# A change to a kernel

A Trainium2 kernel in raw Bass. Each change is traced through the code before it is run; then its result is given, and at the end why.

## The inputs

The reference program's inputs, by name, type and shape:

~~~text
x: float32 [4, 256, 128]
ctx_1024: float32 [4, 1601, 128]
fside_BxSxS2_0: float32 [4, 256, 1601]
mask_Bx1x1xS2_ff0: float32 [4, 1, 1, 1601]
L0_attn_Wqkv: float32 [384, 128]
L0_attn_Wo: float32 [128, 128]
L0_xattn_Wq: float32 [4, 128, 16, 64]
L0_xattn_Wk: float32 [4, 128, 16, 64]
L0_xattn_Wv: float32 [4, 128, 16, 64]
L0_xattn_Wo: float32 [4, 16, 64, 128]
L0_xattn_Wth: float32 [4, 1, 32]
L0_xattn_bth: float32 [4, 32]
L0_xattn_Wto: float32 [4, 32, 1]
L0_xattn_bto: float32 [4, 1]
L0_xattn_Wf1: float32 [4, 128, 512]
L0_xattn_bf1: float32 [4, 512]
L0_xattn_Wf2: float32 [4, 512, 128]
L0_xattn_bf2: float32 [4, 128]
L0_ffn_Wg: float32 [8, 128]
L0_ffn_W1: float32 [8, 256, 128]
L0_ffn_W2: float32 [8, 128, 256]
L0_ffn_W3: float32 [8, 256, 128]
~~~

## The kernel

This version passes the check below. Parts that the changes do not touch are left out, as marked.

~~~python
from contextlib import ExitStack
import concourse.bass as bass
from concourse import mybir
F32 = mybir.dt.float32
F32R = mybir.dt.float32r
ALU = mybir.AluOpType
ACT = mybir.ActivationFunctionType
P = 128
B, S, D, T = 4, 256, 128, 1601
FT = S // P
L, HEADS, HD, HID = 4, 16, 64, 32
STEPS = L * B
PAIRS = HEADS // 2
UNITS = HEADS * FT
TT = -(-T // P)
LAST = T - (TT - 1) * P
TE = T + T % 2
TG = 4
CUT = 1024
FILT, FB = 512, 4
SH, SHD, GH = 16, 8, 4
SG = SH // GH
E, EH, CAP = 8, 256, 128
TOK = B * S
# ... lines 25 to 55 stand in the diff
    if name in ("OT", "Y"):
        return p - 1, 1 - parity
    return p, parity
# ... lines 59 to 66 stand in the diff
            return ctx.enter_context(nc.sbuf_tensor(name, shape, F32))
        def sem(name):
            return ctx.enter_context(nc.semaphore(name))
# ... lines 70 to 78 stand in the diff
        maskb = sb("maskb", [P, T])
        relu = sb("relu", [P, 2, FT, T])
        nb_next = sb("nb_next", [P, FT, T])
        nb_cur = sb("nb_cur", [P, FT, T])
        ctxT = sb("ctxT", [P, 2, 2, TE])
# ... lines 84 to 90 stand in the diff
        wf2 = sb("wf2", [P, FB, D])
# ... lines 92 to 97 stand in the diff
        qk_sb = sb("qk_sb", [P, 2, 2, 2, S])
        nmA = sb("nmA", [P, 4])
        nm = sb("nm", [P, 4])
# ... lines 101 to 103 left out
        OT = sb("OT", [P, 4, P])
        hT = sb("hT", [P, FB, S])
# ... lines 106 to 112 left out
        (const_ld, coef_ld, x_ld, xT_ld, out_st) = sems("const_ld", "coef_ld", "x_ld", "xT_ld", "out_st")
        (dist_ld, gate_ld, sa_ri, mo_n, carried) = sems("dist_ld", "gate_ld", "sa_ri", "mo_n", "carried")
        w_ld = sems("w_ld0", "w_ld1")
        (mask_ld, ctxT_ld, ctxN_ld, ffn_ld) = sems("mask_ld", "ctxT_ld", "ctxN_ld", "ffn_ld")
        (ctxT_high, ctxT_split, qk_high, x_kept) = sems("ctxT_high", "ctxT_split", "qk_high", "x_kept")
        exp_ld = sems("expert_ld0", "expert_ld1")
        (half_set, coef_neg, nmask_done, nb_copied, dve_chain, var_ready, std_ready, x_written,
         xn_done) = sems("half_set", "coef_neg", "nmask_done", "nb_copied", "dve_chain", "var_ready",
                         "std_ready", "x_written", "xn_done")
        (scores, scored, exped, turned, turn_copied, on_done, rinv_done, mm, mm_copied,
         relu_done, term_done) = sems("scores", "scored", "exped", "turned", "turn_copied",
                                      "on_done", "rinv_done", "mm", "mm_copied", "relu_done", "term_done")
        (sa_qkv, sa_rope, sa_turned, sa_qkT, sa_qm, sa_scores, sa_scored, sa_exp, sa_pT, sa_pTc,
         sa_pv, sa_on, sa_oT, sa_oTc, sa_y) = sems(
            "sa_qkv", "sa_rope", "sa_turned", "sa_qkT", "sa_qm", "sa_scores", "sa_scored", "sa_exp", "sa_pT",
            "sa_pTc", "sa_pv", "sa_on", "sa_oT", "sa_oTc", "sa_y")
        (mo_x, mo_xT, mo_xTc, mo_sc, mo_scc, mo_max, mo_e, mo_w, mo_wT, mo_wTc, mo_h, mo_sil, mo_g, mo_y,
# ... lines 130 to 145 stand in the diff
        v_sa = flatT[:, 1536:1792].rearrange("p (a b) -> p a b", a=2)
        qkT = flatT[:, 1792:2304].rearrange("p (a b) -> p a b", a=2)
        o_sa = flatT[:, 2304:2560].rearrange("p (a b) -> p a b", a=2)
        oT_sa = flatT[:, 2560:2816]
        qm = flatV[:, 0:1024].rearrange("p (a b) -> p a b", a=GH)
# ... lines 151 to 157 left out
        flatD = dist[:, :, :, :].rearrange("p a b c -> p (a b c)")
# ... lines 159 to 175 left out
        tick = sb("tick", [P, 1])
        wT = sb("wT", [P, TILES, E])
        x_tiles = d["x"].rearrange("b (t p) d -> b p t d", p=P)
        f_tiles = d["fside"].rearrange("b (t p) k -> b p t k", p=P)
        def tiles_of(g):
            return range(4 * g, min(4 * g + 4, TT))
        def rows_of(t):
            return P if t < TT - 1 else LAST
        block = ctx.enter_context(nc.Block())
        def apart(eng):
            eng.sem_inc(carried, 1)
        @block.sync
        def _(sp):
            sp.sem_inc(scored, 2)
            sp.sem_inc(turned, 2 * TG)
            sp.sem_inc(turn_copied, 2)
# ... lines 192 to 200 stand in the diff
            sp.dma_start(dist[:, 0], f_tiles[0]).then_inc(dist_ld, 16)
# ... lines 202 to 209 stand in the diff
            sp.dma_start(dist[:, 1], f_tiles[1]).then_inc(dist_ld, 16)
            for p in range(2):
# ... lines 212 to 248 stand in the diff
            for e in range(2):
                sp.dma_start(wexp[:, e], d["wexp"][e]).then_inc(exp_ld[e], 16)
# ... lines 251 to 255 left out
            sp.wait_ge(out_st, 16)
            sp.wait_ge(ctxT_ld, 16 * (STEPS + 1))
# ... lines 258 to 264 stand in the diff
            nc.gpsimd.memset(half[:], 0.5).then_inc(half_set, 1)
            pool.wait_ge(half_set, 1)
            def root(n, width):
                pool.wait_ge(var_ready, n + 1)
                nc.gpsimd.tensor_tensor(sd[:, 0:width], vv[:, 0:width], half[:, 0:width], ALU.pow
                                        ).then_inc(std_ready, 1)
            def split_ctxT(s, parity):
                high, low = ctxT[:, parity, 0, 0:T], ctxT[:, parity, 1, 0:T]
# ... lines 273 to 275 left out
                nc.gpsimd.tensor_tensor(low.bitcast(F32R), ctxT_in[:], high, ALU.subtract).then_inc(ctxT_split, 1)
            with pool.Fori(0, B) as n:
                root(n, FT)
            root(B, FT)
            split_ctxT(0, 0)
            with pool.Fori(0, STEPS) as s:
                pool.wait_ge(scores, 2 * UNITS * s + 2)
                split_ctxT(s + 1, (s + 1) % 2)
                for i in range(NORMS):
                    root(B + 1 + NORMS * s + i, FT)
            for n in range(3):
                root(B + 1 + NORMS * STEPS + n, TILES)
        @block.tensor
        def _(pe):
            mat = nc.tensor.matmul
            def turn(out, in_, k=P):
                return nc.tensor.transpose(out, in_, ident[0:k, 0:k])
            pe.wait_ge(const_ld, 16 * 7)
# ... lines 294 to 300 stand in the diff
                    for ft in range(FT):
                        last = turn(psum[:, 6, (2 * a + ft) * P:(2 * a + ft + 1) * P], qkr[:, ft, a * D:(a + 1) * D])
                last.then_inc(sa_turned, 1)
                with pe.Fori(0, SG) as g:
                    group = b * SG + g
                    for h in range(GH):
                        pe.wait_ge(sa_qm, GH * group + h + 1)
                        mat(psum[:, h, 0:P], qm[:, h, 0:P], qkT[:, 1, 0:P], start=True, stop=True)
                        mat(psum[:, h, P:3 * P], qm[:, h, P:2 * P], qkT[:, 1, :], start=True, stop=True
                            ).then_inc(sa_scores, 1)
                    for h in range(GH):
# ... lines 312 to 314 left out
                        for c in range(3):
                            last = turn(psum[:, 4 + h % 2, c * P:(c + 1) * P], s_sa[:, h, c * P:(c + 1) * P])
                        last.then_inc(sa_pT, 1)
                    pe.wait_ge(sa_pTc, GH * group + GH)
                    for h in range(GH):
                        vs = [v_sa[:, ft, bass.ds(g * (GH * SHD) + h * SHD, SHD)] for ft in range(FT)]
                        o = [psum[:, 7, (a * GH + h) * SHD:(a * GH + h + 1) * SHD] for a in range(2)]
                        mat(o[0], pT_sa[:, h, 0:P], vs[0], start=True, stop=True)
                        mat(o[1], pT_sa[:, h, P:2 * P], vs[0], start=True, stop=False)
                        last = mat(o[1], pT_sa[:, h, 2 * P:3 * P], vs[1], start=False, stop=True)
                    last.then_inc(sa_pv, 1)
                pe.wait_ge(sa_on, (b + 1) * SG)
                for ft in range(FT):
                    last = turn(psum[:, 6, ft * P:(ft + 1) * P], o_sa[:, ft, :])
# ... lines 329 to 342 stand in the diff
                    pe.wait_ge(w_ld[parity], 16 * (s * (PAIRS // 2) + p // 2 + 1))
                    last = mat(ps[:, 0:S], wpair[:, parity, 0, :], xnT[:, 0], start=True, stop=True)
# ... lines 345 to 379 stand in the diff
                        z = min(a + 512, hi)
                        for part, (qp, cp) in enumerate(((1, 0), (0, 1), (0, 0))):
                            last = mat(psum[:, 2 * c + i, 0:z - a],
                                       qk_sb[:, parity, qp, k // 2, (k % 2) * P:(k % 2 + 1) * P].bitcast(F32R),
                                       ctxT[:, of_step, cp, a:z].bitcast(F32R),
                                       start=(part == 0), stop=(part == 2))
                    last.then_inc(scores, 1)
            def unit_turn(s, u, k, groups):
                n = s * UNITS + u
                for g in groups:
                    if g == 0:
                        pe.wait_ge(exped, n + 1)
                    pe.wait_ge(turn_copied, TG * n + g + 1)
                    for i, t in enumerate(tiles_of(g)):
# ... lines 394 to 446 stand in the diff
            pe.wait_ge(mo_xTc, 1)
            pe.wait_ge(gate_ld, 16)
            for c in range(2):
                last = mat(psum[0:E, 2 + c, :], wgT, x2T[:, c * 512:(c + 1) * 512], start=True, stop=True)
# ... lines 451 to 482 left out
        def _(act):
            fun = nc.scalar.activation
            def bias_relu(n, buf, slot, first):
                act.wait_ge(term_done, n + 1)
                fun(relu[:, buf], slot, ACT.Relu, bias=coef[:, 1, bass.ds(n, 1)],
                    scale=coef[:, 0, bass.ds(n, 1)]).then_inc(relu_done, 1)
            act.wait_ge(coef_ld, 16 * 4)
            act.wait_ge(dist_ld, 16)
            with act.Fori(0, B * SG) as group:
# ... lines 492 to 500 left out
                for h in range(GH):
                    act.wait_ge(sa_pT, GH * group + h + 1)
                    fun(pT_sa[:, h, :], psum[:, 4 + h % 2, 0:3 * P], ACT.Copy).then_inc(sa_pTc, 1)
            def unit_exp(s, u, k):
                n = s * UNITS + u
# ... lines 506 to 508 left out
            def unit_copy(s, u, k, groups):
                n = s * UNITS + u
                for g in groups:
                    act.wait_ge(turned, TG * (n + 2) + g + 1)
                    if g == 0:
                        act.wait_ge(on_done, n + 3)
                    ts = tiles_of(g)
                    m = rows_of(ts[-1])
                    fun(probT[0:m, k % 2, ts[0]:ts[-1] + 1, :],
# ... lines 518 to 536 stand in the diff
                act.wait_ge(mo_h, i + 1)
                if i >= 2:
                    act.wait_ge(mo_g, i - 1)
                fun(sil[:, i % 2, 0:512], psum[:, 2 * (i % 2), :], ACT.Silu).then_inc(mo_sil, 1)
        @block.vector
        def _(dve):
            v = nc.vector
            chain = {"base": 0, "n": 0}
            def link(ins):
                chain["n"] += 1
                ins.then_inc(dve_chain, 1)
                dve.wait_ge(dve_chain, chain["base"] + chain["n"])
            def norm(n, src, width, before, after, out, done):
                for t in range(width):
                    last = v.bn_stats(bn[:, t, :], src(t))
                link(last)
                apart(dve)
                for t in range(width):
                    last = v.bn_aggr(mv[:, t, :], bn[:, t, :])
                link(last)
                v.tensor_scalar(vv[:, 0:width], mv[:, 0:width, 1], before, None, ALU.add).then_inc(var_ready, 1)
                dve.wait_ge(std_ready, n + 1)
                link(v.tensor_scalar(rs[:, 0:width], sd[:, 0:width], after, None, ALU.add))
                link(v.reciprocal(rs[:, 0:width], rs[:, 0:width]))
                for t in range(width):
                    last = v.tensor_scalar(out(t), src(t), mv[:, t, 0:1], rs[:, t:t + 1], ALU.subtract, ALU.mult)
                last.then_inc(done, 1)
            def bias_term(n, buf, first, tiles=range(FT), out=nb_next):
                if 0 in tiles:
                    dve.wait_ge(relu_done, n + 1)
                    dve.wait_ge(term_done, n + 2)
# ... lines 568 to 572 left out
                if FT - 1 in tiles:
                    last.then_inc(term_done, 1)
# ... lines 575 to 578 left out
            dve.wait_ge(mask_ld, 16)
            for ft in range(FT):
                last = v.tensor_scalar(nb_next[:, ft, :], maskb[:], -1.0, nbto[:, 0:1], ALU.mult, ALU.add)
            last.then_inc(nmask_done, 1)
            dve.wait_ge(nmask_done, 1)
            dve.wait_ge(const_ld, 16 * 7)
            setup = chain["n"]
            with dve.Fori(0, B) as b:
                chain["base"], chain["n"] = setup + b * CHAIN_SA, 0
                dve.wait_ge(sa_qkv, FT * (b + 1))
                for ft in range(FT):
                    ps = psum[:, 6 + ft, 0:2 * D]
# ... lines 591 to 596 left out
                v.tensor_tensor(qkr, rot1, rot2, ALU.add).then_inc(sa_rope, 1)
# ... lines 598 to 600 left out
                with dve.Fori(0, SG) as g:
# ... lines 602 to 605 left out
                    for h in range(GH):
                        dve.wait_ge(sa_scores, GH * group + h + 1)
                        for a, (lo, hi) in enumerate(((0, P), (P, 3 * P))):
                            apart(dve)
                            v.tensor_tensor_reduce(out=s_sa[:, h, lo:hi], in0=psum[:, h, lo:hi],
                                                   in1=cmask[:, lo:hi], scale=1.0, scalar=BIG, op0=ALU.add,
# ... lines 612 to 617 left out
                    v.tensor_tensor(o_sa[:, :, bass.ds(g * GH * SHD, GH * SHD)].rearrange("p a (h c) -> p a h c", c=SHD),
                                    psum[:, 7, 0:2 * GH * SHD].rearrange("p (a h c) -> p a h c", a=2, c=SHD),
                                    ri_sa[:].rearrange("p a (h o) -> p a h o", o=1).to_broadcast([P, 2, GH, SHD]),
                                    ALU.mult).then_inc(sa_on, 1)
                dve.wait_ge(sa_oT, b + 1)
# ... lines 623 to 635 stand in the diff
                elif kind in ("Q", "Q0"):
                    for h in range(2):
                        k = slice(h * HD, (h + 1) * HD)
                        last = v.tensor_scalar(q_sb[k, h, :], ps[k, 0:S], -float(HD) ** -0.5, None, ALU.mult)
# ... lines 640 to 660 stand in the diff
                for c, (lo, hi) in enumerate(((0, CUT), (CUT, T))):
                    dve.wait_ge(scores, 2 * n + c + 1)
                    if c == 1:
                        dve.wait_ge(scored, 2 * n + 3)
                    apart(dve)
                    v.tensor_tensor_reduce(
                        out=prob[:, k % 2, lo:hi],
# ... lines 668 to 693 stand in the diff
                                      parity if k >= 2 else 1 - parity)
                        elif name:
                            copy(name, s, base + off, 6 + (odd + off) % 2, *pair_of(name, p, parity))
                        off += 1 if name else 0
                    bias_term(*term, [1], out)
            chain["base"], chain["n"] = after_sa, 0
            dve.wait_ge(x_written, B)
            v.tensor_copy(x_sa[:], xs[:]).then_inc(x_kept, 1)
# ... lines 702 to 748 stand in the diff
            link(v.tensor_tensor(acc.rearrange("p t d -> p (t d)"), x2.rearrange("p t d -> p (t d)"),
                                 x_sa[:].rearrange("p b t d -> p (b t d)"), ALU.add))
            norm(first + 1, lambda t: acc[:, t, :], TILES, 1e-5, 0.0, lambda t: x2[:, t, :], mo_x)
            dve.wait_ge(mo_x, 1)
            link(v.tensor_copy(acc, x2))
            dve.wait_ge(mo_xT, 1)
            v.tensor_copy(x2T, psum[:, 0:2, :].rearrange("p a b -> p (a b)")).then_inc(mo_xTc, 1)
            dve.wait_ge(mo_sc, 1)
            v.tensor_copy(sc8, psum[0:E, 2:4, :].rearrange("p a b -> p (a b)"))
            link(v.tensor_copy(work, psum[0:E, 2:4, :].rearrange("p a b -> p (a b)")))
            for r in range(CAP // 8):
                link(v.max(top8[:], work))
                if r == 0:
                    v.tensor_scalar(sm8[:, 0:1], top8[:, 0:1], -1.0, None, ALU.mult).then_inc(mo_max, 1)
                    v.memset(tick[:], 0.0).then_inc(mo_scc, 1)
# ... lines 764 to 769 left out
            v.tensor_scalar(w8, w8, sm8[:, 2:3], None, ALU.mult).then_inc(mo_w, 1)
            def gate(i):
# ... lines 772 to 775 left out
                v.tensor_tensor(gat[:, hh, c * 512:(c + 1) * 512], sil[:, i % 2, 0:512],
                                psum[:, 2 * (i % 2) + 1, :], ALU.mult).then_inc(mo_g, 1)
            for e in range(E):
# ... lines 779 to 785 left out
                for c in range(2):
                    dve.wait_ge(mo_y, 2 * e + c + 1)
                    for i in range(4):
                        t = 4 * c + i
                        last = v.scalar_tensor_tensor(out=acc[:, t, :], in0=psum[:, 4 + c, i * P:(i + 1) * P],
                                                      scalar=wT[:, t, e:e + 1], in1=acc[:, t, :],
                                                      op0=ALU.mult, op1=ALU.add)
                    last.then_inc(mo_acc, 1)
            dve.wait_ge(mo_acc, 2 * E)
            norm(first + 2, lambda t: acc[:, t, :], TILES, 1e-5, 0.0, lambda t: yout[:, t, :], out_ready)
def kernel(**inputs):
# ... lines 797 to 803 left out
    by_pair = lambda w: w.reshape(L, D, PAIRS, P).transpose(0, 2, 1, 3)
    turned = lambda w: w.reshape(L, D, PAIRS, P).transpose(0, 2, 3, 1)
    wo_apart = np.zeros((L, PAIRS, 2, HD, 2, D), np.float32)
# ... lines 807 to 813 stand in the diff
    freq = np.exp(-np.float32(np.log(10000.0)) * np.arange(0, SHD, 2, dtype=np.float32) / np.float32(SHD))
    angle = np.repeat(pos[:, None] * freq[None, :].astype(np.float32), 2, axis=1)
    sign = np.tile(np.array([-1.0, 1.0], np.float32), SHD // 2)
    wide = lambda a: np.tile(a.astype(np.float32), (1, 2 * SH)).reshape(FT, P, 2 * D).transpose(1, 0, 2)
    upper = np.where(np.arange(P)[None, :] > np.arange(P)[:, None], 1e30, 0.0).astype(np.float32)
    cmask = np.concatenate([upper, np.zeros((P, P), np.float32), upper], axis=1)
    hmask = np.where(np.arange(P)[:, None] // SHD == np.arange(SH)[None, :], -float(SHD) ** -0.5, 0.0)
    arrays = {
        "x": x, "xT": x.transpose(0, 2, 1), "fside": f("fside_BxSxS2_0"),
        "mask": f("mask_Bx1x1xS2_ff0").reshape(B, 1, T), "ctxT": ctx.transpose(0, 2, 1), "ctx": ctx,
        "wqkvT": f("L0_attn_Wqkv").T, "woT": f("L0_attn_Wo").T,
        "wpair": wpair.reshape(L * PAIRS, P, 5, P),
        "wth": f("L0_xattn_Wth").reshape(L, HID)[steps].reshape(1, -1),
        "bth": f("L0_xattn_bth")[steps].reshape(1, -1),
# ... lines 828 to 842 left out
~~~

## The check

Each version is built for the chip and then run in the instruction-level simulator with its race detector on. The run must end, and the outputs must be finite and agree with the reference within bounds. A version can fail by a data race, a semaphore race, a deadlock, NaN or inf, wrong values, a read of memory that it has not written, or a refusal by the build. The simulator fills memory that was never written with NaN and refuses most reads of bytes that still belong to an earlier tile.

## Change 1, to the kernel above

~~~diff
--- before.py
+++ after.py
@@ -25,31 +25,42 @@
 TILES = TOK // P
 BIG = 3.0e38
 START = ["XN1", "Q0", "QK0"]
-FIRST = [(None, "VO0", "Q"), (None, "QK0", None), ("PV", None, None), ("PV", None, None)]
-MIDDLE = [("PV", "VO", "Q"), ("PV", "QK", None), ("PV", "OT", None), ("PV", "Y", None)]
-FINAL = [("PV", "VO", None), ("PV", "XN1", None), ("PV", "OT", "Q"), ("PV", "Y", "QK")]
-TAIL = ["PV", "PV", "OT0", "Y0", "XN2", "H0", "H1", "Y2"]
+OPENING = [(None, "VO", "Q"), (None, "QK0"), ("PV",), ("PV",)]
+MIDDLE = [("PV", "VO", "Q"), ("PV", "QK"), ("PV", "OT"), ("PV", "Y")]
+FINAL = [("PV", "VO"), ("PV", "XN1"), ("PV", "OT", "Q"), ("PV", "Y", "QK")]
+SECOND = [("PV", "VO", "Q", "XN2"), ("PV", "QK", "H0"), ("PV", "OT", "H1"), ("PV", "Y", "Y2", "Y3")]
 def flat(kind):
     return [name for slot in kind for name in slot if name]
+AHEAD = 2
 PER_PAIR = len(flat(MIDDLE))
-BASE_MIDDLE = len(flat(FIRST)) - PER_PAIR
-BASE_TAIL = BASE_MIDDLE + PER_PAIR * (PAIRS - 1) + len(flat(FINAL))
-TASKS = BASE_TAIL + len(TAIL)
+OPENED = len(START) + len(flat(OPENING)) + PER_PAIR
+AT_FINAL = PER_PAIR * (PAIRS - 1 - AHEAD)
+AT_FIRST = AT_FINAL + len(flat(FINAL))
+AT_SECOND = AT_FIRST + PER_PAIR
+TASKS = AT_SECOND + len(flat(SECOND))
+assert TASKS % 2 == 0
 NORMS = 2
 CHAIN_SA = 3 + 4
 CHAIN_STEP = 2 * 4 + 1
-QK_AT = flat(MIDDLE).index("QK")
-def pairs_of(s, emit, each_j):
-    def middle(p, half, kind, qk_task=None):
-        emit(s, p, half, kind, BASE_MIDDLE + PER_PAIR * p, (BASE_MIDDLE + PER_PAIR * half) % 2,
-             BASE_MIDDLE + PER_PAIR * (p - 1) + QK_AT if qk_task is None else qk_task)
-    emit(s, 0, 0, FIRST, 0, 0, None)
-    middle(1, 1, MIDDLE, flat(FIRST).index("QK0"))
-    with each_j(1, PAIRS // 2 - 1) as j:
+def task_number(s, local):
+    return OPENED + s * TASKS + local
+def opening(emit):
+    first = len(START)
+    emit(0, 0, 0, OPENING, first, first % 2, first - 1)
+    second = first + len(flat(OPENING))
+    emit(0, 1, 1, MIDDLE, second, second % 2, first + flat(OPENING).index("QK0"))
+def turn_of(s, emit, each_j):
+    def one(step, p, parity, kind, local, odd, qk_local):
+        emit(step, p, parity, kind, task_number(s, local), (OPENED + odd) % 2, task_number(s, qk_local))
+    qk = flat(MIDDLE).index("QK")
+    with each_j(0, (PAIRS - 1 - AHEAD) // 2) as j:
         for half in range(2):
-            middle(2 * j + half, half, MIDDLE)
-    middle(PAIRS - 2, 0, MIDDLE)
-    middle(PAIRS - 1, 1, FINAL)
+            one(s, 2 * j + AHEAD + half, half, MIDDLE, 2 * PER_PAIR * j + PER_PAIR * half, PER_PAIR * half,
+                2 * PER_PAIR * j + PER_PAIR * (half - 1) + qk)
+    one(s, PAIRS - 2, 0, MIDDLE, AT_FINAL - PER_PAIR, AT_FINAL - PER_PAIR, AT_FINAL - 2 * PER_PAIR + qk)
+    one(s, PAIRS - 1, 1, FINAL, AT_FINAL, AT_FINAL, AT_FINAL - PER_PAIR + qk)
+    one(s + 1, 0, 0, MIDDLE, AT_FIRST, AT_FIRST, AT_FINAL + flat(FINAL).index("QK"))
+    one(s + 1, 1, 1, SECOND, AT_SECOND, AT_SECOND, AT_FIRST + qk)
 def pair_of(name, p, parity):
     if name in ("Q", "QK", "QK0"):
         return p + 1, 1 - parity
@@ -59,8 +70,6 @@
 def weights_row(s, p):
     step, pair = (s, p) if p < PAIRS else (s + 1, p - PAIRS)
     return (step // B * PAIRS + pair) % (L * PAIRS)
-def task_number(s, local):
-    return len(START) + s * TASKS + local
 def build(nc, d):
     with ExitStack() as ctx:
         def sb(name, shape):
@@ -70,9 +79,9 @@
         psum = ctx.enter_context(nc.psum_tensor("banks", [P, 8, 512], F32))
         ident = sb("ident", [P, P])
         half = sb("half", [P, 8])
-        coef = sb("coef", [P, 2, (STEPS + 1) * HID])
-        negc = sb("negc", [P, (STEPS + 1) * HID])
-        nbto = sb("nbto", [P, STEPS + 1])
+        coef = sb("coef", [P, 2, (STEPS + 2) * HID])
+        negc = sb("negc", [P, (STEPS + 2) * HID])
+        nbto = sb("nbto", [P, STEPS + 2])
         xs = sb("xs", [P, B, FT, D])
         x_sa = sb("x_sa", [P, B, FT, D])
         dist = sb("dist", [P, 2, FT, T])
@@ -84,7 +93,7 @@
         ctxT_in = sb("ctxT_in", [P, T])
         prob = sb("prob", [P, 2, T])
         probT = sb("probT", [P, 2, TT, P])
-        ctxN = sb("ctxN", [P, TT, P])
+        ctxN = sb("ctxN", [P, 2, TT, P])
         wpair = sb("wpair", [P, 2, 5, P])
         vo = sb("vo", [P, 2, 2, P])
         wf1 = sb("wf1", [P, FILT])
@@ -92,6 +101,7 @@
         bf1 = sb("bf1", [P, FB])
         bf2 = sb("bf2", [P, D])
         xcur = sb("xcur", [P, FT, D])
+        xmid = sb("xmid", [P, FT, D])
         xn = sb("xn", [P, FT, D])
         xnT = sb("xnT", [P, 2, S])
         q_sb = sb("q_sb", [P, 2, S])
@@ -130,16 +140,17 @@
          mo_acc, out_ready) = sems(
             "mo_x", "mo_xT", "mo_xTc", "mo_sc", "mo_scc", "mo_max", "mo_e", "mo_w", "mo_wT", "mo_wTc", "mo_h",
             "mo_sil", "mo_g", "mo_y", "mo_acc", "out_ready")
-        sa_x = sb("sa_x", [P, FT, D])
-        sa_xT = sb("sa_xT", [P, S])
-        cos = sb("cos", [P, FT, 2 * D])
-        sin = sb("sin", [P, FT, 2 * D])
-        wqkvT = sb("wqkvT", [P, 3 * D])
-        woT = sb("woT", [P, D])
+        flatD1 = dist[:, 1].rearrange("p a b -> p (a b)")
+        cos = flatD1[:, 0:4 * D].rearrange("p (a b) -> p a b", a=FT)
+        sin = flatD1[:, 4 * D:8 * D].rearrange("p (a b) -> p a b", a=FT)
+        wqkvT = flatD1[:, 8 * D:11 * D]
+        woT = flatD1[:, 11 * D:12 * D]
+        cmask = flatD1[:, 12 * D:15 * D]
+        sa_x = flatD1[:, 15 * D:17 * D].rearrange("p (a b) -> p a b", a=FT)
+        sa_xT = flatD1[:, 17 * D:19 * D]
         hmask = sb("hmask", [P, SH])
-        cmask = sb("cmask", [P, 3 * P])
         flatT = probT[:, :, :, :].rearrange("p a b c -> p (a b c)")
-        flatV = ctxN[:, :, :].rearrange("p a b -> p (a b)")
+        flatV = ctxN[:, 0].rearrange("p a b -> p (a b)")
         qkr = flatT[:, 0:512].rearrange("p (a b) -> p a b", a=2)
         rot1 = flatT[:, 512:1024].rearrange("p (a b) -> p a b", a=2)
         rot2 = flatT[:, 1024:1536].rearrange("p (a b) -> p a b", a=2)
@@ -192,9 +203,9 @@
             sp.sem_inc(on_done, 4)
             sp.sem_inc(mm_copied, 2)
             sp.sem_inc(term_done, 2)
-            for dst, name in ((ident, "ident"), (wqkvT, "wqkvT"), (woT, "woT"), (hmask, "hmask"),
+            for dst, name in ((ident[:], "ident"), (wqkvT, "wqkvT"), (woT, "woT"), (hmask[:], "hmask"),
                               (cmask, "cmask"), (cos, "cos"), (sin, "sin")):
-                sp.dma_start(dst[:], d[name]).then_inc(const_ld, 16)
+                sp.dma_start(dst, d[name]).then_inc(const_ld, 16)
             for dst, name in ((coef[:, 0], "wth"), (coef[:, 1], "bth"), (negc[:], "wto"), (nbto[:], "bto")):
                 sp.dma_start(dst, d[name].to_broadcast(dst.shape)).then_inc(coef_ld, 16)
             sp.dma_start(maskb[:], d["mask"][0].to_broadcast([P, T])).then_inc(mask_ld, 16)
@@ -202,8 +213,8 @@
             sp.wait_ge(nmask_done, 1)
             sp.dma_start(maskb[:], d["mask"][1].to_broadcast([P, T])).then_inc(mask_ld, 16)
             with sp.Fori(0, B) as b:
-                sp.dma_start(sa_xT[:], d["xT"][b]).then_inc(xT_ld, 16)
-                sp.dma_start(sa_x[:], x_tiles[b]).then_inc(x_ld, 16)
+                sp.dma_start(sa_xT, d["xT"][b]).then_inc(xT_ld, 16)
+                sp.dma_start(sa_x, x_tiles[b]).then_inc(x_ld, 16)
                 sp.wait_ge(x_written, b + 1)
                 apart(sp)
             sp.wait_ge(dist_ld, 16)
@@ -212,37 +223,48 @@
                 sp.dma_start(wpair[:, p], d["wpair"][p]).then_inc(w_ld[p], 16)
             def load_ctxT(s):
                 sp.dma_start(ctxT_in[:], d["ctxT"][s % B]).then_inc(ctxT_ld, 16)
-            def load_ctxN(s):
+            def load_ctxN(s, parity):
                 rows = d["ctx"][s % B]
                 whole = (TT - 1) * P
-                sp.dma_start(ctxN[:, 0:TT - 1], rows[0:whole].rearrange("(t p) d -> p t d", p=P)).then_inc(ctxN_ld, 16)
-                sp.dma_start(ctxN[0:LAST, TT - 1], rows[whole:T]).then_inc(ctxN_ld, 16)
+                sp.dma_start(ctxN[:, parity, 0:TT - 1], rows[0:whole].rearrange("(t p) d -> p t d", p=P)
+                             ).then_inc(ctxN_ld, 16)
+                sp.dma_start(ctxN[0:LAST, parity, TT - 1], rows[whole:T]).then_inc(ctxN_ld, 16)
             def load_ffn(s):
                 layer = s // B % L
                 for dst, name in ((wf1, "wf1"), (wf2, "wf2"), (bf1, "bf1")):
                     sp.dma_start(dst[:], d[name][layer]).then_inc(ffn_ld, 16)
                 sp.dma_start(bf2[:], d["bf2"][layer].to_broadcast([P, D])).then_inc(ffn_ld, 16)
+            def load_weights(s, p, number, half):
+                sp.wait_ge(mm, number + 1)
+                apart(sp)
+                sp.dma_start(wpair[:, half], d["wpair"][weights_row(s, p)]).then_inc(w_ld[half], 16)
             load_ctxT(0)
-            load_ctxN(0)
+            load_ctxN(0, 0)
             load_ffn(0)
+            sp.wait_ge(term_done, HID + 3)
+            sp.dma_start(maskb[:], d["mask"][2 % B].to_broadcast([P, T])).then_inc(mask_ld, 16)
+            load_weights(0, 2, len(START) + flat(OPENING).index("VO"), 0)
+            load_weights(0, 3, OPENED - PER_PAIR + flat(MIDDLE).index("VO"), 1)
             with sp.Fori(0, STEPS) as s:
                 sp.wait_ge(ctxT_split, s + 1)
                 apart(sp)
                 load_ctxT(s + 1)
-                sp.wait_ge(dist_ld, 16 * (s + 2))
+                sp.wait_ge(mm, task_number(s, 0))
                 apart(sp)
+                load_ctxN(s + 1, (s + 1) % 2)
                 sp.wait_ge(relu_done, HID * (s + 1))
+                apart(sp)
                 sp.dma_start(dist[:, s % 2], f_tiles[(s + 2) % B]).then_inc(dist_ld, 16)
-                sp.wait_ge(term_done, HID * (s + 1) + 3)
-                sp.dma_start(maskb[:], d["mask"][(s + 2) % B].to_broadcast([P, T])).then_inc(mask_ld, 16)
-                for p in range(PAIRS):
-                    at = (flat(FIRST).index("VO0") if p == 0 else
-                          BASE_MIDDLE + PER_PAIR * p + flat(MIDDLE).index("VO"))
-                    sp.wait_ge(mm, task_number(s, at) + 1)
-                    sp.dma_start(wpair[:, p % 2], d["wpair"][weights_row(s, p + 2)]).then_inc(w_ld[p % 2], 16)
-                sp.wait_ge(mm, task_number(s, BASE_TAIL + 1) + 1)
-                load_ctxN(s + 1)
+                starts = [PER_PAIR * i for i in range(PAIRS - AHEAD)] + [AT_FIRST, AT_SECOND]
+                for i, at in enumerate(starts):
+                    name = FINAL if at == AT_FINAL else SECOND if at == AT_SECOND else MIDDLE
+                    load_weights(s, AHEAD + i + 2, task_number(s, at + flat(name).index("VO")), i % 2)
+                    if at == AT_FIRST:
+                        sp.wait_ge(term_done, HID * (s + 2) + 3)
+                        apart(sp)
+                        sp.dma_start(maskb[:], d["mask"][(s + 3) % B].to_broadcast([P, T])).then_inc(mask_ld, 16)
                 sp.wait_ge(x_written, B + s + 1)
+                apart(sp)
                 load_ffn(s + 1)
             sp.wait_ge(mo_x, 1)
             sp.dma_start(wgT, d["wgT"]).then_inc(gate_ld, 16)
@@ -258,7 +280,8 @@
             sp.wait_ge(ctxN_ld, 16 * 2 * (STEPS + 1))
             sp.wait_ge(ffn_ld, 16 * 4 * (STEPS + 1))
             for ld in w_ld:
-                sp.wait_ge(ld, 16 * (STEPS * PAIRS // 2 + 1))
+                sp.wait_ge(ld, 16 * (STEPS * PAIRS // 2 + 2))
+            sp.wait_ge(mask_ld, 16 * (STEPS + 3))
         @block.gpsimd
         def _(pool):
             nc.gpsimd.memset(ctxT[:, :, :, T:TE], 0.0)
@@ -294,7 +317,7 @@
             with pe.Fori(0, B) as b:
                 pe.wait_ge(xT_ld, 16 * (b + 1))
                 for ft in range(FT):
-                    mat(psum[:, 6 + ft, 0:3 * D], sa_xT[:, ft * P:(ft + 1) * P], wqkvT[:], start=True, stop=True
+                    mat(psum[:, 6 + ft, 0:3 * D], sa_xT[:, ft * P:(ft + 1) * P], wqkvT, start=True, stop=True
                         ).then_inc(sa_qkv, 1)
                 pe.wait_ge(sa_rope, b + 1)
                 for a in range(2):
@@ -329,14 +352,15 @@
                 last.then_inc(sa_oT, 1)
                 pe.wait_ge(sa_oTc, b + 1)
                 for ft in range(FT):
-                    last = mat(psum[:, 7, ft * P:(ft + 1) * P], oT_sa[:, ft * P:(ft + 1) * P], woT[:],
+                    last = mat(psum[:, 7, ft * P:(ft + 1) * P], oT_sa[:, ft * P:(ft + 1) * P], woT,
                                start=True, stop=True)
                 last.then_inc(sa_y, 1)
-            def task(kind, s, local, bank, p, parity):
-                n, ps = task_number(s, local), psum[:, bank, :]
-                pe.wait_ge(mm_copied, n + (2 if kind[-1] == "0" or kind in ("XN2", "Y2") else 1))
+            def task(kind, s, n, bank, p, parity):
+                ps = psum[:, bank, :]
+                pe.wait_ge(mm_copied, n + (2 if kind in ("Q0", "QK0") else 1))
                 if kind[0] == "X":
-                    pe.wait_ge(xn_done, 1 if isinstance(s, int) else NORMS * (s + 1) + (1 if kind == "XN2" else 0))
+                    pe.wait_ge(xn_done, 1 if isinstance(s, int) else
+                               NORMS * (s + 1) if kind == "XN1" else NORMS * s + 1)
                     for ft in range(FT):
                         last = turn(ps[:, ft * P:(ft + 1) * P], xn[:, ft, :])
                 elif kind in ("Q", "Q0"):
@@ -345,35 +369,35 @@
                 elif kind in ("QK", "QK0"):
                     last = mat(ps, wpair[:, parity, 1, :], q_sb[:, :, :].rearrange("p h c -> p (h c)"),
                                start=True, stop=True)
-                elif kind in ("VO", "VO0"):
+                elif kind == "VO":
                     last = mat(ps[:, 0:2 * P], wpair[:, parity, 2, :],
                                wpair[:, parity, 3:5, :].rearrange("p h c -> p (h c)"), start=True, stop=True)
-                elif kind in ("OT", "OT0"):
+                elif kind == "OT":
                     pe.wait_ge(on_done, 4 + s * UNITS + 4 * (p + 1))
                     for k in range(4):
                         last = turn(ps[:, k * P:(k + 1) * P], On[:, parity, k, :])
-                elif kind in ("Y", "Y0"):
+                elif kind == "Y":
                     for ft in range(FT):
                         for h in range(2):
                             last = mat(ps[:, ft * P:(ft + 1) * P], OT[:, 2 * h + ft, :], vo[:, parity, h, :],
                                        start=(h == 0), stop=(h == 1))
                 elif kind[0] == "H":
                     if kind == "H0":
-                        pe.wait_ge(ffn_ld, 16 * 4 * (s + 1))
+                        pe.wait_ge(ffn_ld, 16 * 4 * s)
                     for i in range(2):
                         f = 2 * int(kind[1]) + i
                         last = mat(ps[:, i * S:(i + 1) * S], wf1[:, f * P:(f + 1) * P], xnT[:, 1],
                                    start=True, stop=True)
                 else:
-                    for ft in range(FT):
-                        for f in range(FB):
-                            last = mat(ps[:, ft * P:(ft + 1) * P], hT[:, f, ft * P:(ft + 1) * P], wf2[:, f, :],
-                                       start=(f == 0), stop=(f == FB - 1))
+                    ft = int(kind[1]) - 2
+                    for f in range(FB):
+                        last = mat(ps[:, 0:P], hT[:, f, ft * P:(ft + 1) * P], wf2[:, f, :],
+                                   start=(f == 0), stop=(f == FB - 1))
                 last.then_inc(mm, 1)
             def unit_scores(s, u, k, parity, qk_task, of_step):
                 n = s * UNITS + u
                 if qk_task is not None:
-                    pe.wait_ge(mm_copied, task_number(s, qk_task) + 3)
+                    pe.wait_ge(mm_copied, qk_task + 3)
                 for c, (lo, hi) in enumerate(((0, CUT), (CUT, TE))):
                     pe.wait_ge(scored, 2 * n + c + 1)
                     for i, a in enumerate(range(lo, hi, 512)):
@@ -394,53 +418,43 @@
                         m = rows_of(t)
                         last = turn(psum[0:m, 4 + g % 2, i * P:(i + 1) * P], prob[:, k % 2, t * P:t * P + m])
                     last.then_inc(turned, 1)
-            def unit_pv(s, u, k, local, bank):
+            def unit_pv(s, u, k, number, bank, of_step):
                 n = s * UNITS + u
                 pe.wait_ge(turn_copied, TG * (n + 1) + 2)
-                pe.wait_ge(mm_copied, task_number(s, local) + 1)
+                pe.wait_ge(mm_copied, number + 1)
                 for t in range(TT):
                     m = rows_of(t)
-                    last = mat(psum[:, bank, 0:P], probT[0:m, k % 2, t, :], ctxN[0:m, t, :],
+                    last = mat(psum[:, bank, 0:P], probT[0:m, k % 2, t, :], ctxN[0:m, of_step, t, :],
                                start=(t == 0), stop=(t == TT - 1))
                 last.then_inc(mm, 1)
             def pair(s, p, parity, kind, base, odd, qk_task):
                 off = 0
+                leads = isinstance(p, int) and p == 0
                 for k in range(4):
                     u = 4 * p + k
-                    if kind is not FIRST or k >= 1:
-                        unit_scores(s, u, k, parity, qk_task if k == 0 else None, s % 2)
+                    if leads and k == 0:
+                        pe.wait_ge(ctxT_split, s + 1)
+                    unit_scores(s, u, k, parity, qk_task if k == 0 else None, s % 2)
+                    if kind is not OPENING or k >= 1:
                         unit_turn(s, u - 1, (k - 1) % 4, (0, 1))
                     if kind[k][0]:
-                        if kind is FIRST and k == 2:
+                        if leads and k == 2:
                             pe.wait_ge(ctxN_ld, 32 * (s + 1))
-                        unit_pv(s, u - 2, (k - 2) % 4, base + off, 6 + (odd + off) % 2)
+                        unit_pv(s, u - 2, (k - 2) % 4, base + off, 6 + (odd + off) % 2,
+                                (s + 1) % 2 if leads and k < 2 else s % 2)
                         off += 1
-                    if kind is not FIRST or k >= 1:
+                    if kind is not OPENING or k >= 1:
                         unit_turn(s, u - 1, (k - 1) % 4, (2, 3))
                     for name in kind[k][1:]:
-                        if name:
-                            task(name, s, base + off, 6 + (odd + off) % 2, *pair_of(name, p, parity))
-                            off += 1
-            def first_scores(s):
-                pe.wait_ge(ctxT_split, s + 1)
-                unit_scores(s, 0, 0, 0, None, s % 2)
+                        task(name, s, base + off, 6 + (odd + off) % 2, *pair_of(name, p, parity))
+                        off += 1
             for i, name in enumerate(START):
-                task(name, -1, TASKS - len(START) + i, 6 + i % 2, PAIRS, 0)
-            pe.wait_ge(mm_copied, len(START) + 2)
-            first_scores(0)
+                task(name, -1, i, 6 + i % 2, PAIRS, 0)
+            opening(pair)
             with pe.Fori(0, STEPS) as s:
-                pairs_of(s, pair, pe.Fori)
-                for i, name in enumerate(TAIL):
-                    at = (BASE_TAIL + i, 6 + (BASE_TAIL + i) % 2)
-                    if name == "PV":
-                        unit_pv(s, UNITS - 2 + i, 2 + i, *at)
-                        if i == 0:
-                            unit_turn(s, UNITS - 1, 3, range(TG))
-                    else:
-                        task(name, s, *at, PAIRS - 1, 1)
-                    if name == "Y0":
-                        first_scores(s + 1)
+                turn_of(s, pair, pe.Fori)
             pe.wait_ge(mo_x, 1)
+            pe.wait_ge(turn_copied, TG * (STEPS * UNITS + 4 * AHEAD - 1) + 2)
             for t in range(TILES):
                 last = turn(psum[:, t // 4, t % 4 * P:(t % 4 + 1) * P], x2[:, t, :])
             last.then_inc(mo_xT, 1)
@@ -518,19 +532,20 @@
                         psum[0:m, 4 + g % 2, 0:len(ts) * P].rearrange("p (t q) -> p t q", q=P), ACT.Copy
                         ).then_inc(turn_copied, 1)
             def pair(s, p, parity, kind, base, odd, qk_task):
+                if isinstance(p, int) and p == 0:
+                    act.wait_ge(dist_ld, 16 * (s + 2))
                 for k in range(4):
                     u = 4 * p + k
-                    go = kind is not FIRST or k >= 1
+                    turned_before = kind is not OPENING or k >= 1
                     bias_relu((s + 1) * HID + u, k % 2, dist[:, (s + 1) % 2], False)
-                    if go:
+                    if turned_before:
                         unit_copy(s, u - 1, (k - 1) % 4, (0, 1))
                     unit_exp(s, u, k)
-                    if go:
+                    if turned_before:
                         unit_copy(s, u - 1, (k - 1) % 4, (2, 3))
+            opening(pair)
             with act.Fori(0, STEPS) as s:
-                act.wait_ge(dist_ld, 16 * (s + 2))
-                pairs_of(s, pair, act.Fori)
-                unit_copy(s, UNITS - 1, 3, range(TG))
+                turn_of(s, pair, act.Fori)
             act.wait_ge(mo_max, 1)
             fun(ex8, sc8, ACT.Exp, bias=sm8[:, 0:1]).then_inc(mo_e, 1)
             for i in range(4 * E):
@@ -623,13 +638,13 @@
                 v.tensor_copy(oT_sa, psum[:, 6, 0:S]).then_inc(sa_oTc, 1)
                 dve.wait_ge(sa_y, b + 1)
                 dve.wait_ge(x_ld, 16 * (b + 1))
-                link(v.tensor_tensor(xcur[:], sa_x[:], psum[:, 7, 0:S].rearrange("p (a c) -> p a c", a=2), ALU.add))
+                link(v.tensor_tensor(xcur[:], sa_x, psum[:, 7, 0:S].rearrange("p (a c) -> p a c", a=2), ALU.add))
                 norm(b, lambda t: xcur[:, t, :], FT, 1e-5, 0.0, lambda t: xs[:, b, t, :], x_written)
                 chain_sa = chain["n"]
             assert chain_sa == CHAIN_SA, chain_sa
             after_sa = setup + B * CHAIN_SA
-            def copy(kind, s, local, bank, p, parity):
-                n, ps = task_number(s, local), psum[:, bank, :]
+            def copy(kind, s, n, bank, p, parity):
+                ps = psum[:, bank, :]
                 dve.wait_ge(mm, n + 1)
                 if kind[0] == "X":
                     last = v.tensor_copy(xnT[:, int(kind == "XN2")], ps[:, 0:S])
@@ -640,21 +655,26 @@
                 elif kind in ("QK", "QK0"):
                     high, low = (qk_sb[:, parity, i].rearrange("p h c -> p (h c)") for i in range(2))
                     v.tensor_copy(high.bitcast(F32R), ps).then_inc(qk_high, 1)
-                    dve.wait_ge(qk_high, 1 if isinstance(s, int) else s * PAIRS + p + 1)
+                    dve.wait_ge(qk_high, s * PAIRS + p + 1)
                     last = v.tensor_tensor(low.bitcast(F32R), ps, high, ALU.subtract)
-                elif kind in ("VO", "VO0"):
+                elif kind == "VO":
                     last = v.tensor_copy(vo[:, parity], ps[:, 0:2 * P].rearrange("p (h c) -> p h c", h=2))
-                elif kind in ("OT", "OT0"):
+                elif kind == "OT":
                     last = v.tensor_copy(OT[:], ps.rearrange("p (k c) -> p k c", k=4))
-                elif kind in ("Y", "Y0"):
+                elif kind == "Y":
                     before = xs[:, s % B] if isinstance(p, int) and p == 0 else xcur[:]
                     last = v.tensor_tensor(xcur[:], before, ps[:, 0:S].rearrange("p (a c) -> p a c", a=2), ALU.add)
+                elif kind in ("Y2", "Y3"):
+                    ft = int(kind[1]) - 2
+                    last = v.tensor_tensor(xs[:, (s + B - 1) % B, ft], xmid[:, ft], ps[:, 0:P], ALU.add)
                 elif kind[0] == "H":
                     for i in range(2):
                         f = 2 * int(kind[1]) + i
                         last = v.tensor_scalar(hT[:, f, :], ps[:, i * S:(i + 1) * S], bf1[:, f:f + 1], 0.0,
                                                ALU.add, ALU.max)
                 last.then_inc(mm_copied, 1)
+                if kind == "Y3":
+                    v.memset(tick[:], 0.0).then_inc(x_written, 1)
             def unit_add(s, u, k):
                 n = s * UNITS + u
                 dve.wait_ge(turned, TG * (n + 1))
@@ -668,26 +688,42 @@
                         in0=psum[:, 2 * c:2 * c + 2, :].rearrange("p a b -> p (a b)")[:, 0:hi - lo],
                         in1=nb_cur[:, k % 2, lo:hi], scale=1.0, scalar=BIG if c == 0 else nmA[:, k:k + 1],
                         op0=ALU.add, op1=ALU.min, accum_out=(nmA if c == 0 else nm)[:, k:k + 1]).then_inc(scored, 1)
-            def unit_norm(s, u, k, local, bank, parity):
+            def unit_norm(s, u, k, number, bank, parity):
                 n = s * UNITS + u
-                dve.wait_ge(mm, task_number(s, local) + 1)
+                dve.wait_ge(mm, number + 1)
                 v.reciprocal(rinv[:, k:k + 1], rsum[:, k:k + 1]).then_inc(rinv_done, 1)
                 dve.wait_ge(rinv_done, n + 1)
                 v.tensor_scalar(On[:, parity, k, :], psum[:, bank, 0:P], rinv[:, k:k + 1], None, ALU.mult
                                 ).then_inc(mm_copied, 1)
                 v.memset(tick[:], 0.0).then_inc(on_done, 1)
+            def negate_mask(s):
+                dve.wait_ge(term_done, HID * s + 2)
+                dve.wait_ge(mask_ld, 16 * (s + 1))
+                v.tensor_scalar(maskb[:], maskb[:], -1.0, nbto[:, bass.ds(s, 1)], ALU.mult, ALU.add
+                                ).then_inc(nmask_done, 1)
+                dve.wait_ge(nmask_done, s + 1)
             def pair(s, p, parity, kind, base, odd, qk_task):
                 off = 0
+                leads = isinstance(p, int) and p == 0
+                if leads:
+                    negate_mask(s + 1)
                 for k in range(4):
                     u = 4 * p + k
                     unit_add(s, u, k)
-                    term = ((s + 1) * HID + u, k % 2, kind is FIRST and k == 0)
+                    term = ((s + 1) * HID + u, k % 2, leads and k == 0)
                     out = nb_cur if kind is FINAL and k == 3 else nb_next
                     bias_term(*term, [0], out)
                     if kind is FINAL and k == 0:
                         dve.wait_ge(x_written, s + 2)
                         norm(B + 1 + NORMS * s, lambda t: xs[:, (s + 1) % B, t, :], FT, 0.0, 1e-6,
                              lambda t: xn[:, t, :], xn_done)
+                    if kind is SECOND and k == 0:
+                        dve.wait_ge(mm_copied, base + 2)
+                        norm(B + NORMS * s, lambda t: xcur[:, t, :], FT, 0.0, 1e-6, lambda t: xn[:, t, :], xn_done)
+                        dve.wait_ge(ffn_ld, 16 * 4 * s)
+                        link(v.tensor_tensor(xmid[:], xcur[:],
+                                             bf2[:].rearrange("p (o c) -> p o c", o=1).to_broadcast([P, FT, D]),
+                                             ALU.add))
                     for name in kind[k]:
                         if name == "PV":
                             unit_norm(s, u - 2, (k - 2) % 4, base + off, 6 + (odd + off) % 2,
@@ -702,47 +738,21 @@
             norm(B, lambda t: xs[:, 0, t, :], FT, 0.0, 1e-6, lambda t: xn[:, t, :], xn_done)
             dve.wait_ge(term_done, HID + 2)
             v.tensor_copy(nb_cur[:], nb_next[:]).then_inc(nb_copied, 1)
+            dve.wait_ge(nb_copied, 1)
             for i, name in enumerate(START):
-                copy(name, -1, TASKS - len(START) + i, 6 + i % 2, PAIRS, 0)
-            after_start = after_sa + chain["n"]
+                copy(name, -1, i, 6 + i % 2, PAIRS, 0)
+            opening(pair)
+            after_opening = after_sa + chain["n"]
             with dve.Fori(0, STEPS) as s:
-                chain["base"], chain["n"] = after_start + s * CHAIN_STEP, 0
-                dve.wait_ge(nb_copied, 1)
-                dve.wait_ge(term_done, HID * (s + 1) + 2)
-                dve.wait_ge(mask_ld, 16 * (s + 2))
-                v.tensor_scalar(maskb[:], maskb[:], -1.0, nbto[:, bass.ds(s + 1, 1)], ALU.mult, ALU.add
-                                ).then_inc(nmask_done, 1)
-                dve.wait_ge(nmask_done, s + 2)
-                pairs_of(s, pair, dve.Fori)
-                for i, name in enumerate(TAIL):
-                    local, bank = BASE_TAIL + i, 6 + (BASE_TAIL + i) % 2
-                    n = task_number(s, local)
-                    if name == "XN2":
-                        dve.wait_ge(mm_copied, n + 2)
-                        norm(B + 2 + NORMS * s, lambda t: xcur[:, t, :], FT, 0.0, 1e-6, lambda t: xn[:, t, :],
-                             xn_done)
-                        dve.wait_ge(xn_done, 1 + NORMS * (s + 1))
-                        dve.wait_ge(ffn_ld, 16 * 4 * (s + 1))
-                        link(v.tensor_tensor(xcur[:], xcur[:],
-                                             bf2[:].rearrange("p (o c) -> p o c", o=1).to_broadcast([P, FT, D]),
-                                             ALU.add))
-                    if name == "Y2":
-                        dve.wait_ge(mm, n + 1)
-                        v.tensor_tensor(xs[:, s % B], xcur[:],
-                                        psum[:, bank, 0:S].rearrange("p (a c) -> p a c", a=2), ALU.add
-                                        ).then_inc(mm_copied, 1)
-                        v.memset(tick[:], 0.0).then_inc(x_written, 1)
-                    elif name == "PV":
-                        unit_norm(s, UNITS - 2 + i, 2 + i, local, bank, 1)
-                    else:
-                        copy(name, s, local, bank, PAIRS - 1, 1)
+                chain["base"], chain["n"] = after_opening + s * CHAIN_STEP, 0
+                turn_of(s, pair, dve.Fori)
                 chain_step = chain["n"]
             assert chain_step == CHAIN_STEP, chain_step
-            chain["base"], chain["n"] = after_start + STEPS * CHAIN_STEP, 0
+            chain["base"], chain["n"] = after_opening + STEPS * CHAIN_STEP, 0
             first = B + 1 + NORMS * STEPS
             dve.wait_ge(x_written, B + STEPS)
             dve.wait_ge(dist_ld, 16 * (STEPS + 2))
-            dve.wait_ge(relu_done, HID * (STEPS + 1))
+            dve.wait_ge(relu_done, HID * (STEPS + 1) + 4 * AHEAD)
             dve.wait_ge(x_kept, 1)
             norm(first, lambda t: xs[:, t // FT, t % FT, :], TILES, 0.0, 1e-6, lambda t: x2[:, t, :], mo_n)
             dve.wait_ge(mo_n, 1)
@@ -807,7 +817,7 @@
     for h in range(2):
         wo_apart[:, :, h, :, h, :] = Wo.reshape(L, PAIRS, 2, HD, D)[:, :, h]
     wpair = np.concatenate([by_pair(Wq), turned(Wk), turned(Wv), wo_apart.reshape(L, PAIRS, P, 2 * D)], axis=3)
-    steps = [s // B % L for s in range(STEPS + 1)]
+    steps = [s // B % L for s in range(STEPS + 2)]
     W1, W3, W2 = f("L0_ffn_W1"), f("L0_ffn_W3"), f("L0_ffn_W2")
     W2T = W2.transpose(0, 2, 1).reshape(E, 2, P, D).transpose(0, 2, 1, 3).reshape(E, P, 2 * D)
     pos = np.arange(S, dtype=np.float32)
~~~

### Trace

1. Hunks in order.
- Task tables: OPENING, MIDDLE, FINAL, SECOND; new numbering; `turn_of` rotates the loop by AHEAD=2 pairs.
- coef, negc, nbto grow by one step; ctxN gets two halves; xmid is new.
- The self-attention constants (all but `hmask`) and inputs become views of `dist[:, 1]`.
- SP: loads, waits and order change (ctxN, dist, mask, weights, ffn).
- PE: absolute task numbers, Y2 and Y3 split, `of_step` for ctxN, a new epilogue wait.
- ACT: `dist_ld` wait moves to pair 0.
- DVE: `negate_mask`, the XN2 norm inside SECOND, xmid, epilogue count.
- Host: `steps` has STEPS+2 entries.

2. Numbers. OPENING has 5 tasks, MIDDLE 9, FINAL 10, SECOND 14. OPENED = 3+5+9 = 17, AT_FINAL = 45, AT_FIRST = 55, AT_SECOND = 64, TASKS = 78, which is even. The j loop gives pairs 2,3,4,5 at locals 0,9,18,27; pair 6 is at 36 and FINAL at 45. Bank parity follows the number, since 18j and 78s are even. PE and DVE walk the same tables.

3. Space. Added bytes per partition: ctxN 6656, coef 256, negc 128, nbto 4, xmid 1024: 8068. Removed: sa_x 1024, sa_xT 1024, cos and sin 4096, wqkvT 1536, woT 512, cmask 1536: 9728. The total falls by 1660.

4. Does the overlay on `dist[:, 1]` fit and stay ordered? It uses 19*128 = 2432 of 3202 floats. The ACT terms of the first phase read `dist[:, 0]`. `f_tiles[1]` is issued after SP's Fori has seen x_written = 4. That count follows sa_y (woT), the xcur add (sa_x) and the last cmask read on DVE. The DMA of `sa_xT` for b+1 also waits x_written b+1. Ordered.

5. QK waits. Opening: qk_task = 2, wait mm_copied 5 = three copies plus 2, exact. Pair 1: QK0 is number 5, wait 8. Pair 2 in turn 0: local -5 gives 12, QK of pair 1 (8+4). In turn s≥1 local -5 is local 73 of the turn before, which is SECOND index 9, H1, whereas QK is index 5. Is this a hang? PE has already issued H1, Y2 and Y3, and DVE copies them before pair 2, so the wait is only stricter than needed. Pair 0 of s+1: AT_FINAL+9 = 54, the real QK.

6. Dependencies within the `n + 1` wait, which covers task n-2. MIDDLE: Q 2, QK 4; OT 6, Y 8. FINAL: XN1 3, Q 6, QK 9; OT 5, Y 8. SECOND: XN2 3, H0 6, H1 9, Y2 12; OT 8, Y 11. OPENING's Q 4, QK0 5 are adjacent and QK0 uses `n + 2`. All covered.

7. Weights. Parity 0 loads: pairs 0 and 2 first, then four a turn. Q for pair 8 (FINAL) waits 4s+5 loads; the fifth is issued at pair 6's VO (i=4). Q for pair 1 of s+1 needs load 4s+5 on parity 1, issued at AT_FINAL's VO (i=5). Every overwrite follows the VO that last reads the buffer. The end count 4*STEPS+2 matches.

8. ctxN. Load s+1 waits `mm >= 17+78s`; the last PV from the other half belongs to step s-1 and ran in turn s-1's pair 0, k<2, where `of_step` is `(s + 1) % 2` of the new step, the old parity. The reader waits `ctxN_ld >= 32*(s'+1)` at k=2. The opening reads half 0 after 32.

9. dist. Turn s refills half s%2 after relu_done 32(s+1), which ends terms of group s. Pair 0 of step s+1 uses that half and waits 16(s+3); 2+(s+1) loads give this. The removed `dist_ld` wait: can two fills be in flight? `mm >= 17+78s` implies PVs of step s, hence ACT past its `dist_ld 16*(s+2)` wait. It cannot.

10. Mask. Opening: `negate_mask(1)` waits term_done 34, mask_ld 32, nmask_done 2. mask[2] loads after term_done 35, when term 32 has read maskb. Turn s: DVE waits mask_ld 16(s+3) and term_done 32(s+2)+2, which is also the end of FINAL's write of nb_cur before `unit_add`. SP reloads at 32(s+2)+3. The last value is 16(STEPS+3), as waited.

11. ctxT and the pool engine. Pool iteration s waits scores 64s+2, splits s+1 into the half that step s-1 has finished with, then does two roots. Pair 0 of s+1 waits split s+2. The load comes at the start of SP's turn s, and SP enters that turn after turn s-1's Y3. No cycle.

12. Norms and x. xn_done: 1, then FINAL 2(s+1), SECOND 2(s+1)+1, matching PE. std numbers: B+1+2s and B+2+2s. XN2's norm waits `mm_copied >= base + 2`, so pair 7's Y is in xcur, and the link writes xmid before SECOND's Y overwrites xcur. Y2 and Y3 write `xs[(s'+3)%4]`, which is step s'-1. Pair 0's Y, copied in SECOND, gets p=0 and reads `xs[s'%4]`. FINAL waits x_written s+2, and B+s is available. Links: 4+4+1 = 9 = CHAIN_STEP.

13. ffn. H0 waits 64(s+1), loads 0..s. The next load follows Y3 through x_written, after the bf2, wf1 and wf2 reads. Terms reach (STEPS+1)*32+7 and nbto index STEPS+1, inside the grown tensors.

14. Epilogue. Extra units run to STEPS*32+7; the last turned is +6. PE's `turn_copied` wait is 4*(512+7)+2, exactly the end value, so banks 4 and 5 are free. Banks 0 to 3 were read by DVE before mo_x. relu_done 32*17+8 matches the last ACT read of dist. ACT's last exp and copy on prob and probT may still run while DVE writes x2. The lines placing x2 and acc are left out; the visible epilogue base is flatD, which is guarded.

15. Weighing. No printed line fails. The riskiest new access is the reuse of `dist[:, 1]`, closed by `sp.wait_ge(x_written, b + 1)`; next is ctxN's second half, closed by `sp.wait_ge(mm, task_number(s, 0))`. What remains is a possible overlay of epilogue buffers on prob or probT, in lines not shown. The forecast is a pass.

Verdict before the run: it passes the check (chance of passing: 77 in 100).

### Result

The version passed the check.

## Why change 1 passed

A near version failed with a data race:

~~~text
RaceCondition: Single-core race (core 0)
READ(qk_sb) without proper synchronization with prior op WRITE(qk_sb) which is DVE instruction #537, but this READ is only synchronized with DVE instructions through #533.
Prior Instruction I-5357 : DVE TensorCopy wait:S[mm]>=6 out=[dt.float32r@qk_sb_set+1024:[[2048, 128], [1, 512]]] in=[dt.float32@banks_set+3584:[[4096, 128], [1, 512]]]  update:S[qk_high]++1
Current Instruction I-5359 : DVE TensorTensor wait:S[qk_high]>=1 out=[dt.float32r@qk_sb_set+1536:[[2048, 128], [1, 512]]] in=[dt.float32@banks_set+3584:[[4096, 128], [1, 512]], dt.float32@qk_sb_set+1024:[[2048, 128], [1, 512]]] op=AluOpType.subtract  update:S[mm_copied]++1
~~~

From that version to this one:

~~~diff
--- before.py
+++ after.py
@@ -656,5 +656,5 @@
                     high, low = (qk_sb[:, parity, i].rearrange("p h c -> p (h c)") for i in range(2))
                     v.tensor_copy(high.bitcast(F32R), ps).then_inc(qk_high, 1)
-                    dve.wait_ge(qk_high, 1 if isinstance(s, int) else s * PAIRS + p + 1)
+                    dve.wait_ge(qk_high, s * PAIRS + p + 1)
                     last = v.tensor_tensor(low.bitcast(F32R), ps, high, ALU.subtract)
                 elif kind == "VO":
~~~

The easiest place to break was the split of `QK0` inside the new `opening(pair)`. DVE writes `high`, then reads it back, and only the wait on `qk_high` orders the two. Before the change, pairs ran only in `Fori`, so a plain integer `s` meant `START` alone, and the old constant 1 was right there. `opening` now emits with integer `s` = 0.

The near version kept `1 if isinstance(s, int)`. Its message shows task 5 (`S[mm]>=6`): the TensorCopy makes increment 2 of `qk_high`, but the TensorTensor waits for `>=1`, already met by `START`. The read is therefore unordered.

Here `s * PAIRS + p + 1` counts every copy. `START` passes -1 and `PAIRS`: -8+8+1 = 1. The opening's targets are pairs 1 and 2: 2 and 3. Turn s waits 8s+4 for pair 2's slot, up to 8s+9 in `FINAL`, then 8s+10 and 8s+11. The next turn begins at 8s+12, without a gap.

The deciding rule is in the message and the Trainium skill's VectorE page: issue order on DVE does not make a same-engine read-after-write safe, so here the wait on `qk_high` must count the TensorCopy that wrote `high`.

The trace in hindsight. The forecast was right. The trace closed task numbering, weights, `ctxN`, `dist`, mask and norms with counts that hold on recount, but it never examined `qk_high`. Step 5 followed only the PE wait `qk_task + 3`, and step 6 only the waits between tasks, so the access that failed in the near version stayed unchecked. Step 4 on the first phase's ACT reads and step 14 on x2 and acc rested on lines left out. The pass settles step 14's open doubt for the simulator only; the chip was not run.

To carry over. When peeled iterations reuse a loop body with plain integer indices, test every `isinstance` branch and recount each same-engine semaphore wait, so that it names the increment of the write it guards.
